# A change to a kernel

A Trainium2 kernel in raw Bass. Each change is traced through the code before it is run; then its result is given, and at the end why.

## The inputs

From the reference program:

~~~python
kernel_name = 'mk_xattn_ffn_d4_seqx_r8_f6d955'
~~~

The reference program's inputs, by name, type and shape:

~~~text
x: float32 [4, 512, 128]
ctx_1024: float32 [4, 32, 128]
mask_Bx1xS2_if1: int32 [4, 1, 32]
mask_BxSxS2_if1: int32 [4, 512, 32]
L0_xattn_Wq: float32 [128, 128]
L0_xattn_Wk: float32 [128, 128]
L0_xattn_Wv: float32 [128, 128]
L0_xattn_Wo: float32 [128, 128]
L0_ffn_gate_w: float32 [128, 8]
L0_ffn_fc_w: float32 [8, 128, 512]
L0_ffn_proj_w: float32 [8, 512, 128]
L1_xattn_Wq: float32 [128, 128]
L1_xattn_bq: float32 [128]
L1_xattn_Wk: float32 [128, 128]
L1_xattn_bk: float32 [128]
L1_xattn_Wv: float32 [128, 128]
L1_xattn_bv: float32 [128]
L1_ffn_Wr: float32 [128, 8]
L1_ffn_br: float32 [8]
L1_ffn_W1: float32 [8, 128, 256]
L1_ffn_b1: float32 [8, 256]
L1_ffn_W2: float32 [8, 256, 128]
L1_ffn_b2: float32 [8, 128]
L2_xattn_Wq: float32 [128, 1024]
L2_xattn_Wkv: float32 [128, 2048]
L2_xattn_Wout: float32 [1024, 128]
L2_xattn_bout: float32 [128]
L2_ffn_w1: float32 [512, 128]
L2_ffn_conv_w: float32 [512, 1, 3]
L2_ffn_conv_b: float32 [512]
L2_ffn_w2: float32 [128, 512]
L3_xattn_Wq: float32 [128, 128]
L3_xattn_bq: float32 [128]
L3_xattn_Wk: float32 [128, 128]
L3_xattn_bk: float32 [128]
L3_xattn_Wv: float32 [128, 128]
L3_xattn_bv: float32 [128]
L3_xattn_Wo: float32 [128, 128]
L3_xattn_bo: float32 [128]
L3_ffn_w_gate: float32 [128, 8]
L3_ffn_w_gate_up: float32 [8, 128, 1024]
L3_ffn_w_down: float32 [8, 512, 128]
~~~

## The kernel

This version passes the check below. Parts that the changes do not touch are left out, as marked.

~~~python
from contextlib import ExitStack
import concourse.bass as bass
from concourse import mybir
F32 = mybir.dt.float32
F32R = mybir.dt.float32r
BF16 = mybir.dt.bfloat16
I32 = mybir.dt.int32
ACT = mybir.ActivationFunctionType
ALU = mybir.AluOpType
AX = mybir.AxisListType
P = 128
B, S, D = 4, 512, 128
# ... lines 13 to 16 left out
TILES = B * S // P
BT = S // P
GROUPS = 2
GT = TILES // GROUPS
# ... lines 21 to 55 left out
def build(nc, p0, p1, p3, cols, rows, bias, x, mask0, mask3, fc0, pj0, fc1, pj1, fc3, pj3,
          wkv, wq2, wout2, w1t, w2t, cw, out):
    ctx = ExitStack()
    with ctx:
        def sb(name, shape, dt):
            return ctx.enter_context(nc.sbuf_tensor(name, shape, dt))
        def sem(name):
            return ctx.enter_context(nc.semaphore(name))
# ... lines 64 to 69 left out
        bank = [ctx.enter_context(nc.psum_tensor(f"bank{i}", [P, 512], F32)) for i in range(8)]
# ... lines 71 to 73 left out
        ones_bf = sb("ones_bf", [P, P], BF16)
# ... lines 75 to 130 left out
        both = sb("both", [P, GROUPS, GT, E], BF16)
# ... lines 132 to 220 left out
        zscale = sb("zscale", [P, 2], F32)
        zinv = sb("zinv", [P, TILES], F32)
        in_w0, in_mask0 = (
            sem(n) for n in ("in_w0", "in_mask0"))
        in_x = [sem(f"in_x{g}") for g in range(GROUPS)]
        in_raw = [sem(f"in_raw{i}") for i in range(RAW)]
        zeroed, const_ready, pool_chain, dve_chain = (
            sem(n) for n in ("zeroed", "const_ready", "pool_chain", "dve_chain"))
        zeros_ready, xn_ready = (
            sem(n) for n in ("zeros_ready", "xn_ready"))
        setup_mm, setup_evac, m_evac, ctx4_ready, mrow_ready = (
            sem(n) for n in ("setup_mm", "setup_evac", "m_evac", "ctx4_ready", "mrow_ready"))
        xt_mm, xt_ready = (
            sem(n) for n in ("xt_mm", "xt_ready"))
        s_mm, s_sub, s_exp, pt_mm, pt_ready = (
            sem(n) for n in ("s_mm", "s_sub", "s_exp", "pt_mm", "pt_ready"))
        o_mm, o_norm, ot_mm, ot_ready, wo_mm, x_added = (
            sem(n) for n in ("o_mm", "o_norm", "ot_mm", "ot_ready", "wo_mm", "x_added"))
        lg_mm, both_ready, rank_mm, routed, dl_ready, ex_ready = (
            sem(n) for n in ("lg_mm", "both_ready", "rank_mm", "routed", "dl_ready", "ex_ready"))
        scattered = [sem(f"scattered{g}") for g in range(GROUPS)]
        y_stored = [sem(f"y_stored{i}") for i in range(RING)]
        gathered = [[sem(f"gathered{g}{k}") for k in range(TOPK)] for g in range(GROUPS)]
        x_loaded = [sem(f"x_loaded{i}") for i in range(RING)]
        w_split = sem("w_split")
        ex_t, ex_xh, ex_xl, ex_up, ex_act = (
            sem(n) for n in ("ex_t", "ex_xh", "ex_xl", "ex_up", "ex_act"))
        ex_ht, ex_hh, ex_hl, ex_dn, ex_y = (
            sem(n) for n in ("ex_ht", "ex_hh", "ex_hl", "ex_dn", "ex_y"))
        stored = sem("stored")
        in_w1, in_w3, in_col, in_row, in_bias, in_rows, in_mask3, in_l2, in_ff2 = (
            sem(n) for n in ("in_w1", "in_w3", "in_col", "in_row", "in_bias", "in_rows", "in_mask3", "in_l2", "in_ff2"))
        s1_mm, s1_evac, s2_mm, s2_evac, s2_act, r_mm, r_evac = (
            sem(n) for n in ("s1_mm", "s1_evac", "s2_mm", "s2_evac", "s2_act", "r_mm", "r_evac"))
        a1_s, a1_sub, a1_exp, a1_p, a1_pt, a1_ptc, a1_o, a1_added = (
            sem(n) for n in ("a1_s", "a1_sub", "a1_exp", "a1_p", "a1_pt", "a1_ptc", "a1_o", "a1_added"))
        x2_n, x2_t, x2_xl, x2_q, x2_m, x2_e, x2_o, x2_ot, x2_otc, x2_y, x2_yc, x2_mm, x2_added = (
            sem(n) for n in ("x2_n", "x2_t", "x2_xl", "x2_q", "x2_m", "x2_e", "x2_o", "x2_ot", "x2_otc", "x2_y", "x2_yc",
                             "x2_mm", "x2_added"))
        fs_sum, fs_mm, fs_ready = (sem(n) for n in ("fs_sum", "fs_mm", "fs_ready"))
        f2_xq, f2_xt, f2_xh, f2_xl, f2_h, f2_z, f2_zq, f2_qt, f2_qtc, f2_dn, f2_added = (
            sem(n) for n in ("f2_xq", "f2_xt", "f2_xh", "f2_xl", "f2_h", "f2_z", "f2_zq", "f2_qt", "f2_qtc",
                             "f2_dn", "f2_added"))
        ex_mul = sem("ex_mul")
        experts_known = sem("experts_known")
# ... lines 266 to 271 stand in the diff
        bias1 = bias_rows[:, 0:E * 256].rearrange("i (e f) -> i e f", e=E)
        bias2 = bias_rows[:, E * 256:].rearrange("i (e f) -> i e f", e=E)
        bias_flat = bias_dram.rearrange("i p c -> i (p c)")
        oT = wkv_s[:, INNER:2 * INNER].rearrange("p (c r) -> p c r", c=IC)
        kq = wkv_s[:, 0:INNER]
        zq = w1_s[:, :].bitcast(BF16).rearrange("p (i f) -> p i f", i=2)
        def y_banks_of(layer):
            return [bank[7]] if layer["up"] > layer["f"] else [bank[7], bank[3]]
        block = ctx.enter_context(nc.Block())
        @block.sync
        def _(sp):
            x_v = x.rearrange("(g t p) d -> g p t d", g=GROUPS, p=P)
            sp.dma_start(X[:, 0:GT, :], x_v[0]).then_inc(in_x[0], 16)
            sp.dma_start(w0[:, :], p0).then_inc(in_w0, 16)
            sp.dma_start(mask0_i[:, :, :], mask0).then_inc(in_mask0, 16)
            sp.dma_start(X[:, GT:TILES, :], x_v[1]).then_inc(in_x[1], 16)
            sp.dma_start(bias_s[:, :], bias).then_inc(in_bias, 16)
            sp.dma_start(col[:, :], cols).then_inc(in_col, 16)
            sp.dma_start(row[:, :], rows).then_inc(in_row, 16)
            sp.dma_start(w1[:, :], p1).then_inc(in_w1, 16)
            sp.dma_start(w3[:, :], p3).then_inc(in_w3, 16)
            def load_weights(n0, matrices):
                for i, (src, width) in enumerate(matrices):
                    n = n0 + i
                    if n >= RAW:
                        sp.wait_ge(w_split, n - RAW + 1)
                    dst = raw[:, n % RAW, 0:width]
                    if src.shape[0] != P:
                        src = src.rearrange("(c p) d -> p c d", p=P)
                        dst = dst.rearrange("p (c d) -> p c d", d=D)
                    sp.dma_start(dst, src).then_inc(in_raw[n % RAW], 16)
            sp.wait_ge(zeros_ready, 1)
            for g in range(GROUPS):
                sp.dma_start(xs_tiles[g].rearrange("t p d -> p t d"),
                             zeros[:, :].unsqueeze(1).broadcast_to([P, NT, D])).then_inc(zeroed, 16)
            load_weights(0, [(w[e], 512) for e in range(E) for w in (fc0, pj0)])
            def experts(layer):
                base = layer * SLOTS
                def load(g, t, s):
                    sp.dma_start(xrow[s][:, :],
                                 xs_tiles[g][bass.ds(t - g * NT, 1)].rearrange("a p d -> p (a d)")).then_inc(x_loaded[s], 16)
                def store(g, t, s):
                    sp.wait_ge(ex_y, t + base + 1)
                    sp.dma_start(ys_tiles[g][bass.ds(t - g * NT, 1)].rearrange("a p d -> p (a d)"),
                                 Y[:, s, :]).then_inc(y_stored[s], 16)
# ... lines 317 to 322 left out
                sp.wait_ge(scattered[0], 16 * TOPK * GT * (layer + 1))
                if layer:
# ... lines 325 to 330 left out
                while t < SLOTS:
                    ends = [e for e in (NT, NT + LAG, SLOTS) if e > t]
                    rounds = (ends[0] - t) // RING if t % RING == 0 else 0
                    if t == NT:
                        sp.wait_ge(scattered[1], 16 * TOPK * GT * (layer + 1))
# ... lines 336 to 380 left out
        def _(pool):
# ... lines 382 to 387 left out
            pool.sem_inc(zeros_ready, 1)
# ... lines 389 to 392 left out
            pool.memset(ones_bf[:, :], 1.0)
# ... lines 394 to 396 left out
            pool.memset(head_mask[:, :], 1.0)
            link(pool.memset(chunk_mask[:, :], 1.0))
            link(pool.affine_select(out=head_mask[:, :], in_=head_mask[:, :], compare_op=ALU.is_ge, fill=0.0,
                                    base=0, pattern=[[-DK, H]], channel_multiplier=1))
            link(pool.affine_select(out=head_mask[:, :], in_=head_mask[:, :], compare_op=ALU.is_ge, fill=0.0,
                                    base=DK - 1, pattern=[[DK, H]], channel_multiplier=-1))
            link(pool.affine_select(out=chunk_mask[:, :], in_=chunk_mask[:, :], compare_op=ALU.is_ge, fill=0.0,
                                    base=0, pattern=[[-K, HPC]], channel_multiplier=1))
            link(pool.affine_select(out=chunk_mask[:, :], in_=chunk_mask[:, :], compare_op=ALU.is_ge, fill=0.0,
                                    base=K - 1, pattern=[[K, HPC]], channel_multiplier=-1))
            link(pool.affine_select(out=before_bf[:, :], in_=ones_bf[:, :], compare_op=ALU.is_ge, fill=0.0,
                                    base=-1, pattern=[[1, P]], channel_multiplier=-1))
            bm = batch_mask[:, :].rearrange("p (b k) -> p b k", b=B)
            link(pool.affine_select(out=bm, in_=bm, compare_op=ALU.is_ge, fill=0.0,
                                    base=0, pattern=[[-K, B], [0, K]], channel_multiplier=1))
            link(pool.affine_select(out=bm, in_=bm, compare_op=ALU.is_ge, fill=0.0,
                                    base=K - 1, pattern=[[K, B], [0, K]], channel_multiplier=-1))
            link(pool.affine_select(out=late[:, :], in_=late[:, :], compare_op=ALU.is_ge, fill=0.0,
                                    base=-K, pattern=[[0, 1]], channel_multiplier=1))
            pool.iota(expert_i[:, :], [[-1, E]], base=E, channel_multiplier=0)
            pool.iota(tile_i[:, :, :], [[1, NT], [0, E]], base=0, channel_multiplier=0).then_inc(const_ready, 1)
            pool.wait_ge(const_ready, 1)
            pool.tensor_copy(prefer[:, :], expert_i[:, :])
            pool.tensor_copy(tile_no[:, :, :], tile_i[:, :, :])
            pool.tensor_copy(ident_bf[:, :], ident[:, :])
            for scan in (inc_a[:, :], inc_b[:, :], ahead_a[:, :, :, :], ahead_b[:, :, :, :]):
                ins = pool.memset(scan, 0.0)
            link(ins)
            pool.sem_inc(const_ready, 1)
            def split(n0, matrices):
                for i, dst in enumerate(matrices):
                    n = n0 + i
                    src = raw[:, n % RAW, 0:dst.shape[2]]
                    pool.wait_ge(in_raw[n % RAW], 16 * (n // RAW + 1))
                    link(pool.tensor_copy(dst[:, 0, :], src))
                    pool.tensor_tensor(dst[:, 1, :], src, dst[:, 0, :].bitcast(F32),
                                       ALU.subtract).then_inc(w_split, 1)
            def scatter(r):
                g = r % GROUPS
                if r == 0:
                    pool.wait_ge(zeroed, 16 * GROUPS)
                pool.wait_ge(routed, r + 1)
                for k in range(TOPK):
                    for j in range(GT):
                        t = g * GT + j
# ... lines 442 to 447 stand in the diff
                    pool.wait_ge(y_stored[i], 16 * (m // GROUPS * uses(SLOTS, i) + uses((g + 1) * NT, i)))
                for k, dst in enumerate((XNR[:, g * GT:(g + 1) * GT, :], YG[g][:, :, :])):
                    for j in range(GT):
                        t = g * GT + j
                        pool.indirect_dma_start(
                            out=dst[:, j, :], out_offset=None, in_=ys_dram[g],
                            in_offset=bass.IndirectOffsetOnAxis(ap=slot_i[:, k, t:t + 1], axis=0)).then_inc(gathered[g][k], 16)
            split(0, [w[:, e, :, :] for e in range(E) for w in (WA, WB)])
            w1_halves = [WC[:, e, :, c:c + 256] for e in range(E) for c in (0, 256)]
            split(N_W1, w1_halves[:-RAW])
            scatter(0)
            scatter(1)
            split(N_W3 - RAW, w1_halves[-RAW:])
            link(pool.memset(score_rows[:, :, :], 0.0))
            pool.affine_select(out=score_rows[:, :, :].rearrange("p b (h k) -> p (b h) k", h=H),
                               in_=score_rows[:, :, :].rearrange("p b (h k) -> p (b h) k", h=H),
                               compare_op=ALU.not_equal, fill=1.0, base=-PARTS, pattern=[[0, B * H], [-1, K]],
                               channel_multiplier=1).then_inc(sel_ready, 1)
            gather(0)
            gather(1)
            scatter(2)
            scatter(3)
            gather(2)
            gather(3)
            pool.wait_ge(ex_dn, 2 * SLOTS)
            split(N_W3, [WC[:, e, :, :] for e in range(E)])
            pool.wait_ge(x2_added, 1)
            split(N_D3, [WB[:, e, :, :] for e in range(E)])
            pool.wait_ge(f2_added, TILES)
            split(N_U3, [WA[:, e, :, :] for e in range(E)])
            scatter(4)
            scatter(5)
            gather(4)
            gather(5)
        @block.scalar
        def _(act):
            def evac_xt(n, batches=range(B)):
                for q in batches:
                    act.wait_ge(xt_mm, turn_of(n, q) + 1)
                    act.activation(XT[:, q * BT:(q + 1) * BT, :], bank[4 + q][:, :].rearrange("p (t c) -> p t c", c=P),
                                   ACT.Copy).then_inc(xt_ready, 1)
            def setup(i):
                for b in range(B):
                    act.wait_ge(setup_mm, i * (B + 2) + 2 + b)
# ... lines 492 to 510 left out
            def experts(layer):
                L = MOE[layer]
                f = L["f"]
                nc_f = f // P
                base = layer * SLOTS
# ... lines 516 to 625 left out
        def _(dve):
# ... lines 627 to 666 left out
            def mask_row():
                dve.wait_ge(in_mask0, 16)
                dve.tensor_scalar(mrow, mask0_i[:, :, :].unsqueeze(2).broadcast_to([1, B, H, K]),
# ... lines 670 to 678 left out
            def keys(i):
# ... lines 680 to 683 left out
                else:
# ... lines 685 to 687 left out
                    dve.tensor_copy(bq_cols[:, :, :].rearrange("p a b -> p (a b)")[:, 0::B + 1], bq3.broadcast_to([P, B]))
                    link(dve.tensor_scalar(kT[:, :, :], kps, bk3, None, ALU.add))
                for b in range(B):
                    dve.tensor_tensor(kbd[:, b, :, :], kT[:, b, :].unsqueeze(1).broadcast_to([P, H, K]),
                                      head_mask[:, :].unsqueeze(2).broadcast_to([P, H, K]), ALU.mult).then_inc(setup_evac, 1)
# ... lines 693 to 696 left out
            def values(i):
                dve.wait_ge(setup_mm, (i + 1) * (B + 2))
                for b in range(B):
                    v = bank[3][:, b * P:(b + 1) * P].rearrange("p (c h d) -> p c h d", c=HC, h=HPC)
                    dve.tensor_tensor(VB[:, b, :, 0:HPC * DK].rearrange("p c (h d) -> p c h d", h=HPC), v,
                                      chunk_mask[:, :].unsqueeze(1).unsqueeze(3).broadcast_to([P, HC, HPC, DK]), ALU.mult)
                    ins = dve.tensor_copy(VB[:, b, :, HPC * DK:VW], chunk_mask[:, :].unsqueeze(1).broadcast_to([P, HC, HPC]))
                ins.then_inc(setup_evac, 1)
            def attention(a):
                for s in range(TILES + 6):
                    if s < TILES:
# ... lines 708 to 710 left out
                        dve.tensor_tensor(PR[:, s % 2, :].rearrange("p (h k) -> p h k", h=H), sc,
                                          smax[:, s % 2, :].unsqueeze(2).broadcast_to([P, H, K]),
# ... lines 713 to 723 left out
                    if 0 <= j < TILES:
# ... lines 725 to 727 left out
                        dve.tensor_tensor(ON[:, j % 2, :].rearrange("p (c h d) -> p c h d", c=HC, h=HPC),
                                          o[:, :, 0:HPC * DK].rearrange("p c (h d) -> p c h d", h=HPC),
                                          rsum[:, j % 2, :].rearrange("p (c h) -> p c h", c=HC).unsqueeze(3)
                                          .broadcast_to([P, HC, HPC, DK]), ALU.mult).then_inc(o_norm, 1)
# ... lines 732 to 740 left out
            def router(layer, g):
                r = layer * GROUPS + g
# ... lines 743 to 746 left out
                if layer == 1:
                    link(dve.tensor_tensor(lg[:, :, :], logits, br_all[:, :].unsqueeze(1).broadcast_to(flat), ALU.add))
                else:
                    link(dve.tensor_copy(lg[:, :, :], logits))
                pref = prefer[:, :].unsqueeze(1).broadcast_to(flat)
                def first_of_max(src, mx, onehot):
                    link(dve.tensor_reduce(mx[:, :], src, AX.X, ALU.max))
                    link(dve.tensor_tensor(cand[:, :, :], src, mx[:, :].unsqueeze(2).broadcast_to(flat), ALU.is_equal))
                    link(dve.tensor_tensor(cand[:, :, :], cand[:, :, :], pref, ALU.mult))
                    link(dve.tensor_reduce(c1[:, :], cand[:, :, :], AX.X, ALU.max))
                    link(dve.tensor_tensor(onehot[:, :, :], cand[:, :, :], c1[:, :].unsqueeze(2).broadcast_to(flat),
# ... lines 758 to 768 left out
                dve.tensor_tensor(dl[:, :, :], lg[:, :, :], m1[:, :].unsqueeze(2).broadcast_to(flat), ALU.subtract)
                dve.tensor_tensor(de[:, :], m2[:, :], m1[:, :], ALU.subtract).then_inc(dl_ready, 1)
                dve.wait_ge(rank_mm, r + 1)
                rank, count = bank[2 * g + 1][:, 0:GT * E], bank[2 * g + 1][:, GT * E:(GT + 1) * E]
                link(dve.tensor_scalar(cnt[:, :], count, 1.0 / P, (P - 1) / P - 0.5 + 0.5 / P, ALU.mult, ALU.add))
# ... lines 774 to 780 left out
                link(dve.tensor_tensor(place[:, :, :], rank.rearrange("p (t e) -> p t e", e=E),
                                       start_f[:, :].unsqueeze(1).broadcast_to(flat), ALU.add))
# ... lines 783 to 787 left out
                link(dve.tensor_tensor(le[:, :, :], tile_no[:, :, :],
                                       inc_a[0:1, PAD:].unsqueeze(1).broadcast_to(tiles), ALU.is_ge))
# ... lines 790 to 802 left out
            def experts(layer):
                L = MOE[layer]
                f = L["f"]
                nc_f = f // P
                base = layer * SLOTS
# ... lines 808 to 819 left out
                def y_copy(t, s, turn):
                    if layer or not isinstance(turn, int) or turn:
                        dve.wait_ge(y_stored[s], 16 * (layer * uses(SLOTS, s)) + 16 * turn)
# ... lines 823 to 863 left out
            def setup1():
                dve.wait_ge(in_col, 16)
                dve.wait_ge(s1_mm, 1)
                dve.tensor_scalar(kT[:, :, :], bank[6][:, 0:P].rearrange("p (b k) -> p b k", b=B), bk1, None,
                                  ALU.add).then_inc(s1_evac, 1)
# ... lines 869 to 873 left out
                dve.sem_inc(s1_evac, 1)
            def attention1_softmax(g):
# ... lines 876 to 880 left out
                link(dve.tensor_tensor(PR[:, 1, columns].rearrange("p (b t k) -> p b t k", b=GB, t=BT),
                                       bank[0][:, columns].rearrange("p (b t k) -> p b t k", b=GB, t=BT),
                                       r1[:, g * GB:(g + 1) * GB, :].unsqueeze(2).broadcast_to([P, GB, BT, K]), ALU.add))
                link(dve.tensor_reduce(top, pr, AX.X, ALU.max))
                dve.tensor_tensor(sc, pr, top.unsqueeze(2).broadcast_to([P, GT, K]), ALU.subtract).then_inc(a1_sub, 1)
# ... lines 886 to 890 left out
                dve.tensor_tensor(pr, sc, total.unsqueeze(2).broadcast_to([P, GT, K]), ALU.mult).then_inc(a1_p, 1)
            def attention1_add(g):
                batches = range(g * GB, (g + 1) * GB)
                for b in batches:
                    dve.wait_ge(a1_o, b + 1)
                    xv = X[:, b * BT:(b + 1) * BT, :]
                    dve.tensor_tensor(xv, xv, bank[4 + b][:, :].rearrange("p (t d) -> p t d", d=D),
                                      ALU.add).then_inc(a1_added, 1)
                dve.wait_ge(a1_added, batches[-1] + 1)
# ... lines 900 to 905 left out
            def quantise_x(first, count):
                def of_batches(a):
                    return a.rearrange("p (b t) d -> p b t d", b=B)[:, :, first:first + count, :]
                tiles = [b * BT + i for b in range(B) for i in range(first, first + count)]
# ... lines 910 to 926 left out
                for j, t in enumerate(tiles):
                    dve.tensor_scalar(XQ[:, t, :], XQ[:, t, :], ROUND, qinv[:, j:j + 1], ALU.subtract, ALU.mult).then_inc(f2_xq, 1)
            def xattn2():
# ... lines 930 to 945 left out
                link(dve.tensor_tensor(e16[:, :, :], e16[:, :, :],
                                       sum16[:, :].unsqueeze(1).broadcast_to([P, 2, HL]), ALU.mult))
# ... lines 948 to 950 left out
                dve.tensor_tensor(heads(attn2[:, :]), heads(vall[:, :]),
                                  s16[:, :].unsqueeze(2).broadcast_to([P, HL, DL]), ALU.mult)
                link(dve.tensor_tensor(heads(kq), heads(vsum[:, :]),
                                       e16[:, 1, :].unsqueeze(2).broadcast_to([P, HL, DL]), ALU.mult))
                dve.tensor_tensor(attn2[:, :], attn2[:, :], kq, ALU.add).then_inc(x2_o, 1)
                for b in range(B):
                    t = b * BT
                    dve.tensor_tensor(X[:, t + 1:t + BT, :], X[:, t + 1:t + BT, :],
                                      U[:, b, :].unsqueeze(1).broadcast_to([P, BT - 1, D]), ALU.add)
# ... lines 960 to 992 left out
            def ffn2():
# ... lines 994 to 1015 left out
                def add(p):
                    dve.wait_ge(f2_dn, p + 1)
                    for i in (2 * p, 2 * p + 1):
                        dve.scalar_tensor_tensor(out=X[:, i, :], in0=bank[7][:, i % 2 * D:(i % 2 + 1) * D], scalar=zinv[:, i:i + 1],
                                                 in1=X[:, i, :], op0=ALU.mult, op1=ALU.add).then_inc(f2_added, 1)
# ... lines 1021 to 1026 left out
                for p in range(TILES // 2 + 2):
# ... lines 1028 to 1037 left out
                    if p >= 3:
                        dve.wait_ge(f2_added, 2 * p - 4)
                        pair_stats(p - 3)
                dve.wait_ge(f2_added, TILES)
# ... lines 1042 to 1051 left out
            dve.tensor_copy(ctx4[:, :, :, :], ctxT.rearrange("p (b k) -> p b k", b=B).unsqueeze(2)
                            .broadcast_to([P, B, HPC, K])).then_inc(ctx4_ready, 1)
            dve.wait_ge(in_x[1], 16)
            for t in half(1):
                ins = dve.bn_stats(stats[:, t, :], X[:, t, :])
            link(ins)
            ln_aggregate(everything)
            mask_row()
            ln_rstd(TILES)
            ln_scale(everything, XNR[:, :, :], xn_ready)
            values(0)
            split_biases()
            attention(0)
            dve.wait_ge(const_ready, 2)
            for g in range(GROUPS):
                router(0, g)
            setup1()
            experts(0)
            XN0, XN1 = XNR[:, 0:GT, :], XNR[:, GT:TILES, :]
            combine(0)
            layer_norm(half(0), XN0, xn_ready)
            weight_sums()
            attention1_softmax(0)
            combine(1)
            attention1_add(0)
            layer_norm(everything, XNR[:, :, :], xn_ready)
            router(1, 0)
            attention1_softmax(1)
            attention1_add(1)
            layer_norm(half(1), XN1, xn_ready)
            router(1, 1)
            experts(1)
            combine(GROUPS)
            keys(1)
            mean_value()
            masked_result()
            dve.wait_ge(s2_evac, 2)
            split_taps()
            combine(GROUPS + 1)
            xattn2()
            ffn2()
            attention(1)
            for g in range(GROUPS):
                router(2, g)
            experts(2)
            for g in range(GROUPS):
# ... lines 1098 to 1103 stand in the diff
                ev = i * (B + 1)
                for b in range(B):
                    batch_keys = kbd[:, b, :, :].rearrange("p h k -> p (h k)")
                    pe.wait_ge(setup_evac, ev + b + 1)
                    if b >= 2:
                        pe.wait_ge(m_evac, i * B + b - 1)
                    pe.matmul(bank[1 + b % 2][:, :], wq, batch_keys, start=True, stop=True).then_inc(setup_mm, 1)
                    if i:
                        ins = pe.matmul(bank[4][0:B, :], bq_cols[:, b, :], batch_keys, start=(b == 0), stop=(b == B - 1))
                        if b == B - 1:
                            ins.then_inc(r_mm, 1)
                pe.wait_ge(ctx4_ready, 1)
                for b in range(B):
                    dst = bank[3][:, b * P:(b + 1) * P]
                    ins = pe.matmul(dst, ctx4[:, b, :, :].rearrange("p h k -> p (h k)"), wv, start=True, stop=(i == 0))
                    if i:
                        ins = pe.matmul(dst, ones_row[:, :], bv3, start=False, stop=True)
                ins.then_inc(setup_mm, 1)
            def setup1():
                pe.wait_ge(in_w1, 16)
                pe.wait_ge(in_col, 16)
                pe.wait_ge(in_row, 16)
                pe.matmul(bank[6][:, 0:P], wk1, ctxT, start=True, stop=True).then_inc(s1_mm, 1)
                pe.wait_ge(s1_evac, 1)
                keys = kT[:, :, :].rearrange("p b k -> p (b k)")
                pe.matmul(bank[4][:, 0:P], wq1, keys, start=True, stop=True).then_inc(s1_mm, 1)
                pe.matmul(bank[5][:, 0:P], bq1.broadcast_to([P, P]), keys, start=True, stop=True)
                pe.matmul(bank[5][:, P:P + E], ones_row[:, :], br1, start=True, stop=True).then_inc(s1_mm, 1)
                for b in range(B):
                    dst = bank[7][0:K, b * D:(b + 1) * D]
                    pe.matmul(dst, ctxT[:, b * K:(b + 1) * K], wv1, start=True, stop=False)
                    ins = pe.matmul(dst, ones_row[:, 0:K], bv1, start=False, stop=True)
                ins.then_inc(s1_mm, 1)
            def attention1_scores(n, g):
                if g == 1:
                    pe.wait_ge(fs_read, 1)
                for j in range(g * GT, (g + 1) * GT):
                    b = j // BT
                    pe.wait_ge(xt_ready, turn_of(n, b) + 1)
                    ins = pe.matmul(bank[0][:, j * K:(j + 1) * K], XT[:, j, :], M1[:, b, :], start=True, stop=True)
                ins.then_inc(a1_s, 1)
            def attention1_values(g):
                batches = range(g * GB, (g + 1) * GB)
                pe.wait_ge(a1_p, g + 1)
# ... lines 1148 to 1178 left out
            def masked_result():
                pe.wait_ge(s2_evac, 1)
                for b in range(B):
                    dst = bank[5][:, b * D:(b + 1) * D]
                    pe.matmul(dst, ident[:, b * K:b * K + 1].broadcast_to([P, P]), vo[:, :], start=True, stop=False)
# ... lines 1184 to 1211 left out
                ins.then_inc(x2_mm, 1)
            def taps():
                pe.wait_ge(in_ff2, 64)
                for j in range(TAPS):
                    ins = pe.matmul(bank[1 + j][:, :], ident[0:TAPS, j:j + 1].broadcast_to([TAPS, P]), cw_s[:, :],
                                    start=True, stop=True)
                ins.then_inc(fs_taps, 1)
            def means():
                pe.wait_ge(fs_sum, 1)
                pe.matmul(bank[0][:, GT * K:GT * K + 2], ones_f[:, :], wmean[:, 0, 0:2], start=True, stop=True).then_inc(fs_mm, 1)
            def ffn2():
                def turn_x(b):
                    if b:
                        pe.wait_ge(f2_xl, b)
                    pe.wait_ge(f2_xq, TILES - B + b + 1)
                    for j in range(BT):
                        ins = pe.transpose(bank[6][:, j * P:(j + 1) * P], XQ[:, b * BT + j, :], ident[:, :])
                    ins.then_inc(f2_xt, 1)
                def up(i):
                    b, at = i // BT, i % BT * P
                    pe.wait_ge(f2_xl, b + 1)
                    if i >= 4:
                        pe.wait_ge(f2_z, i - 3)
                    dst = bank[i % 4][:, :]
                    for j in range(TAPS):
                        for k, (v, w) in enumerate(((xqh, w1c_h), (xqh, w1c_l), (xql, w1c_h))):
                            pe.matmul(dst, v[:, b % 2, at + j:at + j + P], w[:, j, :], start=(j == 0 and k == 0), stop=False)
                    pe.matmul(dst, ones_bf[0:PARTS, :], cb[:, :], start=False, stop=True).then_inc(f2_h, 1)
                def turn(i):
                    pe.wait_ge(f2_zq, i + 1)
                    if i >= 2:
                        pe.wait_ge(f2_qtc, i - 1)
                    zb = bank[4 + i % 2][:, 0:F2 // 2].bitcast(BF16)
                    for c in range(F2C):
                        ins = pe.transpose(zb[:, c * P:(c + 1) * P], zq[:, i % 2, c * P:(c + 1) * P], ident_bf[:, :])
                    ins.then_inc(f2_qt, 1)
                def down(p):
                    if p:
                        pe.wait_ge(f2_added, 2 * p)
                    for i in (2 * p, 2 * p + 1):
                        pe.wait_ge(f2_qtc, i + 1)
                        for c in range(F2C):
                            ins = pe.matmul(bank[7][:, i % 2 * D:(i % 2 + 1) * D], zqT[:, i % 2, c, :], w2q[:, c, :],
                                            start=(c == 0), stop=(c == F2C - 1))
# ... lines 1256 to 1261 stand in the diff
                        turn_x(p // 2 + 1)
                    if p < TILES // 2:
                        up(2 * p)
                    if p >= 2:
                        down(p - 2)
                    if p < TILES // 2:
                        up(2 * p + 1)
                    if 1 <= p <= TILES // 2:
                        turn(2 * p - 2)
                        turn(2 * p - 1)
            def transposes(n, batches=range(B)):
                for q in batches:
                    for j in range(BT):
                        pe.wait_ge(xn_ready, turn_of(n, q) * BT + j + 1)
                        ins = pe.transpose(bank[4 + q][:, j * P:(j + 1) * P], XNR[:, q * BT + j, :], ident[:, :])
                    ins.then_inc(xt_mm, 1)
            def attention(a, n):
                def tokens_out(q):
                    pe.wait_ge(xt_ready, turn_of(n, q) + 1)
                def scores(s):
                    b = s // BT
                    tokens_out(b)
                    if s >= 2:
                        pe.wait_ge(s_sub, a * TILES + s - 1)
                    pe.matmul(bank[s % 2][:, :], XT[:, s, :], M[:, b, :], start=True, stop=False)
                    if a == 0:
                        ins = pe.matmul(bank[s % 2][:, :], ones_row_bf[:, :], mrow[:, b, :, :].rearrange("p h k -> p (h k)"),
                                        start=False, stop=True)
                    else:
                        ins = pe.matmul(bank[s % 2][:, :], mfill[:, s * P:(s + 1) * P], score_rows[:, b, :], start=False, stop=True)
# ... lines 1292 to 1297 stand in the diff
                        pe.wait_ge(setup_evac, (a + 1) * (B + 1))
                    if 0 <= j < TILES:
                        pe.wait_ge(s_exp, a * TILES + j + 1)
                        if j >= 2:
                            pe.wait_ge(pt_ready, a * TILES + j - 1)
                        for c in range(HC):
                            ins = pe.transpose(bank[2 + j % 2][:, c * P:(c + 1) * P], PR[:, j % 2, c * P:(c + 1) * P], ident[:, :])
                        ins.then_inc(pt_mm, 1)
                    j = s - 2
                    if 0 <= j < TILES:
                        b = j // BT
                        pe.wait_ge(pt_ready, a * TILES + j + 1)
                        if j < 2:
                            tokens_out(j)
                        else:
                            pe.wait_ge(o_norm, a * TILES + j - 1)
                        for c in range(HC):
                            ins = pe.matmul(bank[4 + j % 2][:, c * VW:(c + 1) * VW], PT[:, j % 2, c, :], VB[:, b, c, :],
                                            start=True, stop=True)
                        ins.then_inc(o_mm, 1)
                    if s + 1 < TILES:
                        scores(s + 1)
                    j = s - 3
                    if 0 <= j < TILES:
                        pe.wait_ge(o_norm, a * TILES + j + 1)
                        if j:
                            pe.wait_ge(ot_ready, a * TILES + j)
                        else:
                            tokens_out(2)
                        pe.transpose(bank[6][:, 0:P], ON[:, j % 2, :], ident[:, :]).then_inc(ot_mm, 1)
                    j = s - 4
                    if 0 <= j < TILES:
                        pe.wait_ge(ot_ready, a * TILES + j + 1)
                        if j:
                            pe.wait_ge(x_added, a * TILES + j)
                        else:
                            tokens_out(3)
                        if a == 0:
                            ins = pe.matmul(bank[7][:, 0:D], OT[:, j % 2, :], wo0, start=True, stop=True)
                        else:
                            pe.matmul(bank[7][:, 0:D], OT[:, j % 2, :], wo3, start=True, stop=False)
                            ins = pe.matmul(bank[7][:, 0:D], ones_bf[0:PARTS, :], bo_rows[:, :], start=False, stop=True)
                        ins.then_inc(wo_mm, 1)
            def logits(n, g, gate_w):
                transposes(n, range(g * GB, (g + 1) * GB))
# ... lines 1343 to 1347 left out
            def ranks(layer, g):
                pe.wait_ge(both_ready, layer * GROUPS + g + 1)
                rank, count = bank[2 * g + 1][:, 0:GT * E], bank[2 * g + 1][:, GT * E:(GT + 1) * E]
                pe.matmul(rank, before_bf[:, :], both[:, g, :, :].rearrange("p t e -> p (t e)"), start=True, stop=False)
                pe.matmul(rank, ones_bf[:, :], ahead_a[:, g, PAD - 1:-1, :].rearrange("p t e -> p (t e)"),
                          start=False, stop=True)
                pe.matmul(count, ones_bf[:, :], ahead_a[:, g, PAD + GT - 1, :], start=True, stop=True).then_inc(rank_mm, 1)
            def router(layer, n, gate_w):
                for g in range(GROUPS):
                    logits(n, g, gate_w)
                for g in range(GROUPS):
                    ranks(layer, g)
            def experts(layer, up, dn):
                L = MOE[layer]
                f, fu = L["f"], L["up"]
                nc_f = f // P
                base = layer * SLOTS
                y_banks = y_banks_of(L)
                def tr_x(t, s4, turn):
                    pe.wait_ge(x_loaded[s4], 16 * (layer * uses(SLOTS, s4)) + 16 * (turn + 1))
                    if layer or not isinstance(t, int) or t:
                        pe.wait_ge(ex_xl, t + base)
                    pe.transpose(bank[6][:, 0:P], xrow[s4][:, :], ident[:, :]).then_inc(ex_t, 1)
                def up_mm(t, s, e, waited=False):
                    if not waited:
                        pe.wait_ge(ex_xl, t + base + 1)
                    for k in range(fu // f):
                        wh, wl = (up[k][:, bass.ds(e, 1), i, 0:f].rearrange("p a f -> p (a f)") for i in range(2))
                        dst = bank[2 * k + s][:, 0:f]
                        pe.matmul(dst, xh[s][:, :], wh, start=True, stop=False)
                        pe.matmul(dst, xh[s][:, :], wl, start=False, stop=False)
                        ins = pe.matmul(dst, xl[s][:, :], wh, start=False, stop=not L["bias"])
                        if L["bias"]:
                            ins = pe.matmul(dst, ones_bf[0:PARTS, :], bias1[:, bass.ds(e, 1), :].rearrange("p a f -> p (a f)"),
                                            start=False, stop=True)
                    ins.then_inc(ex_up, 1)
                def tr_h(t, s):
                    if fu > f:
                        pe.wait_ge(ex_mul, t + 1)
                    else:
                        pe.wait_ge(ex_act, t + base + 1)
                    for c in range(nc_f):
                        ins = pe.transpose(bank[4 + s][:, c * P:(c + 1) * P], hb[s][:, c * P:(c + 1) * P], ident[:, :])
                    ins.then_inc(ex_ht, 1)
                def dn_mm(t, s, e):
                    pe.wait_ge(ex_hl, t + base + 1)
                    if layer or not isinstance(t, int) or t >= len(y_banks):
                        pe.wait_ge(ex_y, t + (base + 1 - len(y_banks)))
                    y = y_banks[s % len(y_banks)][:, 0:2 * D]
                    for c in range(nc_f):
                        w = dn[:, bass.ds(e, 1), :, c * P:(c + 1) * P].rearrange("p a k d -> p (a k) d")
                        pe.matmul(y, hh[s][:, c, :], w, start=(c == 0), stop=False, skip_group_check=True)
                        ins = pe.matmul(y, hl[s][:, c, :], w, start=False, stop=(c == nc_f - 1), skip_group_check=True)
                    if L["bias"]:
                        ins = pe.matmul(y[:, 0:D], ones_bf[0:PARTS, :], bias2[:, bass.ds(e, 1), :].rearrange("p a f -> p (a f)"),
                                        start=False, stop=True, skip_group_check=True)
                    ins.then_inc(ex_dn, 1)
                def experts_of(t, count):
                    _, values = nc.values_load_multi_w_load_instructions(
                        eid_i[0:1, bass.ds(t, count)], engines=[mybir.EngineType.PE], min_val=0, max_val=E - 1,
# ... lines 1408 to 1413 stand in the diff
                up_mm(0, 0, e0)
                tr_x(2, 2, 0)
                up_mm(1, 1, e1)
                tr_h(0, 0)
                def step(i, u, ids):
                    t = RING * i + u
                    tr_x(t + 3, (u + 3) % RING, i + (u + 3) // RING)
                    up_mm(t + 2, u % 2, ids[u + 2], waited=True)
                    tr_h(t + 1, (u + 1) % 2)
                    dn_mm(t, u % 2, ids[u])
                ids = experts_of(0, RING + 2)
                for u in range(RING):
                    step(0, u, ids)
                with pe.Fori(1, ROUNDS) as i:
                    ids = experts_of(RING * i, RING + 2)
                    for u in range(RING):
                        step(i, u, ids)
                ids = experts_of(ROUNDS * RING, SLOTS - ROUNDS * RING)
                for u in range(STEPS % RING):
                    step(ROUNDS, u, ids)
                up_mm(SLOTS - 1, (SLOTS - 1) % 2, ids[-1])
                tr_h(SLOTS - 2, (SLOTS - 2) % 2)
                dn_mm(SLOTS - 3, (SLOTS - 3) % 2, ids[-3])
                tr_h(SLOTS - 1, (SLOTS - 1) % 2)
                dn_mm(SLOTS - 2, (SLOTS - 2) % 2, ids[-2])
                dn_mm(SLOTS - 1, (SLOTS - 1) % 2, ids[-1])
            pe.wait_ge(const_ready, 1)
            pe.wait_ge(in_w0, 16)
            keys(wk0)
            setup(0, wq0, wv0)
            transposes(0)
            pe.wait_ge(mrow_ready, 1)
            attention(0, 0)
            router(0, 1, gate0)
            setup1()
            pe.wait_ge(w_split, 2 * E)
            experts(0, [WA], WB)
            taps()
            pe.wait_ge(s1_evac, 2)
            transposes(2, range(GB))
            means()
            attention1_scores(2, 0)
            attention1_values(0)
            logits(3, 0, gate1)
            transposes(2, range(GB, B))
            ranks(1, 0)
            attention1_scores(2, 1)
            attention1_values(1)
            logits(3, 1, gate1)
            ranks(1, 1)
            pe.wait_ge(in_rows, 32)
            pe.wait_ge(w_split, 4 * E)
            experts(1, [WC[:, :, :, 0:256]], WC[:, :, :, 256:512])
            pe.wait_ge(in_w3, 16)
            keys(wk3)
            setup2()
            masked_result()
# ... lines 1471 to 1476 stand in the diff
            attention(1, 4)
            router(2, 5, gate3)
            pe.wait_ge(w_split, 7 * E)
            experts(2, [WC, WA], WB)
def kernel(**inputs):
    import numpy as _np
    import concourse.bacc as _bacc
    from concourse import mybir as _mybir
    from concourse.bass_utils import run_bass_kernel_spmd as _run
    a = {k: _np.asarray(v) for k, v in inputs.items()}
    ctxT = a["ctx_1024"].reshape(-1, 128).T
    columns = [a[k][:, None] for k in ("L1_xattn_bq", "L1_xattn_bk", "L3_xattn_bq", "L3_xattn_bk")]
    arrays = {
        "p0": _np.concatenate([ctxT, a["L0_xattn_Wk"].T, a["L0_xattn_Wq"], a["L0_xattn_Wv"].T, a["L0_xattn_Wo"].T,
                               a["L0_ffn_gate_w"]], axis=1),
        "p1": _np.concatenate([a["L1_xattn_Wk"].T, a["L1_xattn_Wq"], a["L1_xattn_Wv"].T, a["L1_ffn_Wr"]], axis=1),
        "p3": _np.concatenate([a["L3_xattn_Wk"], a["L3_xattn_Wq"].T, a["L3_xattn_Wv"], a["L3_xattn_Wo"],
                               a["L3_ffn_w_gate"]], axis=1),
        "cols": _np.concatenate(columns, axis=1),
        "rows": _np.concatenate([a["L1_xattn_bv"], a["L3_xattn_bv"], a["L2_xattn_bout"],
                                 a["L1_ffn_br"]])[None],
        "bias": _np.concatenate([a["L1_ffn_b1"].reshape(-1), a["L1_ffn_b2"].reshape(-1),
                                 a["L2_ffn_conv_b"], a["L3_xattn_bo"]]).reshape(128, -1),
        "x": a["x"].reshape(-1, 128),
        "mask0": a["mask_Bx1xS2_if1"].reshape(1, 4, 32),
        "mask3": a["mask_BxSxS2_if1"].reshape(-1, 32).T,
        "fc0": a["L0_ffn_fc_w"],
        "pj0": a["L0_ffn_proj_w"],
        "fc1": a["L1_ffn_W1"],
        "pj1": a["L1_ffn_W2"],
        "fc3": a["L3_ffn_w_gate_up"],
        "pj3": a["L3_ffn_w_down"],
        "wkv": a["L2_xattn_Wkv"],
        "wq2": a["L2_xattn_Wq"],
        "wout2": a["L2_xattn_Wout"],
        "w1t": a["L2_ffn_w1"].T,
        "w2t": a["L2_ffn_w2"].T,
        "cw": a["L2_ffn_conv_w"][:, 0, :].T,
    }
    nc = _bacc.Bacc("TRN2", target_bir_lowering=False, num_devices=1)
    args, maps = [], {}
    for name, v in arrays.items():
        v = _np.ascontiguousarray(v)
        maps[f"in_{name}_dram"] = v
# ... lines 1521 to 1525 left out
~~~

## The check

Each version is built for the chip and then run in the instruction-level simulator with its race detector on. The run must end, and the outputs must be finite and agree with the reference within bounds. A version can fail by a data race, a semaphore race, a deadlock, NaN or inf, wrong values, a read of memory that it has not written, or a refusal by the build. The simulator fills memory that was never written with NaN and refuses most reads of bytes that still belong to an earlier tile.

## Change 1, to the kernel above

~~~diff
--- before.py
+++ after.py
@@ -266,6 +266,7 @@
         bias_split, bias_out, rows_out, in_key_rows, sel_ready, fs_read, fs_taps = (
             sem(n) for n in ("bias_split", "bias_out", "rows_out", "in_key_rows", "sel_ready", "fs_read", "fs_taps"))
         combined = sem("combined")
+        scatter_half = sem("scatter_half")
         N_W1, N_W3 = 2 * E, 4 * E
         N_D3, N_U3 = N_W3 + E, N_W3 + 2 * E
         mask3_i = XNR[0:PARTS + K, :, :].rearrange("p t d -> p (t d)").bitcast(I32)
@@ -442,6 +443,8 @@
                         pool.indirect_dma_start(
                             out=xs_dram[g], out_offset=bass.IndirectOffsetOnAxis(ap=slot_i[:, k, t:t + 1], axis=0),
                             in_=XNR[:, t, :], in_offset=None).then_inc(scattered[g], 16)
+                    if k == 0 and r in (0, 4):
+                        pool.sem_inc(scatter_half, 1)
             def gather(m):
                 g = m % GROUPS
                 for i in range(RING):
@@ -1098,6 +1101,10 @@
                 combine(2 * GROUPS + g)
         @block.tensor
         def _(pe):
+            def warm(count):
+                for _ in range(count):
+                    pe.matmul(bank[7][:, :], ones_bf[:, :], ones_bf[:, :].unsqueeze(1).broadcast_to([P, 4, P]),
+                              start=True, stop=True)
             def keys(wk):
                 pe.matmul(bank[0][:, 0:P], wk, ctxT, start=True, stop=True).then_inc(setup_mm, 1)
             def setup(i, wq, wv):
@@ -1256,6 +1263,8 @@
                     ins.then_inc(f2_dn, 1)
                 pe.wait_ge(fs_ready, 1)
                 pe.wait_ge(const_ready, 2)
+                pe.wait_ge(f2_xq, TILES - B)
+                warm(30)
                 turn_x(0)
                 for p in range(TILES // 2 + 2):
                     if p % 2 == 0 and p // 2 + 1 < B:
@@ -1292,6 +1301,8 @@
                     ins.then_inc(s_mm, 1)
                 pe.wait_ge(m_evac, (a + 1) * B)
                 scores(0)
+                tokens_out(3)
+                warm(18)
                 for s in range(TILES + 5):
                     j = s - 1
                     if j == 0:
@@ -1408,6 +1419,9 @@
                         skip_runtime_bounds_check_because="the numbers are clamped where they are made", bass_reorder=False)
                     return values
                 pe.wait_ge(experts_known, GROUPS * (layer + 1))
+                if layer != 1:
+                    pe.wait_ge(scatter_half, layer // 2 + 1)
+                warm(20)
                 e0, e1 = experts_of(0, 2)
                 tr_x(0, 0, 0)
                 tr_x(1, 1, 0)
@@ -1471,6 +1485,8 @@
             setup(1, wq3, wv3)
             xattn2()
             ffn2()
+            pe.wait_ge(f2_added, TILES)
+            warm(20)
             transposes(4)
             pe.wait_ge(in_key_rows, 16)
             pe.wait_ge(mrow_ready, 2)
~~~

### Trace

1. Hunks in order.
- Semaphore `scatter_half` is added.
- Pool `scatter(r)`: `pool.sem_inc(scatter_half, 1)` after the k=0 DMAs for r=0 and r=4.
- PE helper `warm(count)`: bf16 matmuls of `ones_bf` into all 512 columns of `bank[7]`, start and stop both set, no increment.
- PE `ffn2`: wait `f2_xq` >= TILES - B = 12, then `warm(30)`.
- PE `attention`: `tokens_out(3)`, then `warm(18)` after `scores(0)`.
- PE `experts`: for layers 0 and 2 a wait on `scatter_half` (1, 2), then `warm(20)` in all three layers.
- PE after `ffn2()`: wait `f2_added` >= 16, then `warm(20)`.

2. Are the operands legal? The stationary operand is [128,128] bf16. The moving operand is `ones_bf[:, :].unsqueeze(1).broadcast_to([P, 4, P])`, 512 columns with a zero step. The output is [128,512] fp32, exactly one 2 KiB bank. A three-dimensional moving operand against a two-dimensional output also occurs in `dn_mm`, where `w` is [P, 2, D] and `y` is [P, 2D]. The Trainium skill's PSUM page limits one matmul output to one bank, which holds here. The values are finite sums of 128.

3. Who writes `ones_bf`? Pool runs `pool.memset(ones_bf[:, :], 1.0)`, later reads it in the linked `before_bf` select, and then raises `const_ready` at `tile_i`. PE begins with `pe.wait_ge(const_ready, 1)` and every warm call is later. The body of `link` is left out; the existing PE uses of `ones_bf` rest on the same ordering. No later write to `ones_bf` is printed.

4. `scatter_half` counts. GROUPS=2, so r runs over 0..5. The increment at r=0 gives 1 and at r=4 gives 2. PE waits 0//2+1 = 1 in layer 0 and 2//2+1 = 2 in layer 2. Only Pool increments it, in program order. Can PE block Pool? `scatter(0)` needs `zeroed` 32 and `routed` 1; `scatter(4)` needs `routed` 5 and comes after splits that need `ex_dn`, `x2_added` and `f2_added` 16, all produced before experts(2). PE has issued `ranks` for both groups before it waits. No cycle. The increment is sequencer-only and of the k=0 DMAs proves only that they were issued, but PE uses it for no data: `tr_x` still waits `x_loaded`.

5. Warm in `attention`. Could `bank[7]` still hold batch 3's transposed tokens? ACT reads it in `evac_xt`, `bank[4 + q]` with q=3, then increments `xt_ready`. `tokens_out(3)` waits `turn_of(n, 3) + 1`, which is after that read. The first real use of the bank is at s=4, `pe.matmul(bank[7][:, 0:D], OT..., start=True`. It overwrites columns 0..127, and PE matmuls complete in order. The `wo_mm` reader on DVE starts only after that matmul. Does the earlier wait deadlock? All four transposes were issued before `attention`, and `scores(0)` has already released `s_mm`; the ACT calling order is left out, but its evacuation needs only `xt_mm`. This closes for both a=0 and a=1.

6. Warm after `ffn2()`. The last bank-7 readers are DVE `add(p)`, two tiles each for p=0..7, 16 increments in all. `pe.wait_ge(f2_added, TILES)` waits for all 16. PE has issued every `down(p)` by then, p=7 coming on trip 9, so DVE can finish. The next writer is `transposes(4)`, on PE. This closes.

7. Warm at the start of `ffn2`. `quantise_x(first, count)` handles `count` tiles in each of the four batches, so 12 increments come before the last four. Completion of those DVE instructions follows earlier DVE bank reads. Might `x2_mm`'s result sit in bank 7 and be read after increment 12? Its PE lines and the DVE reader are left out, so this remains undecided and carries no weight.

8. Warm in experts(1). On bank 7 before it are batch 3 of `attention1_values`, read by DVE as `bank[4 + b]`, then the batch-3 transposes of `logits(3, 1, gate1)`. Those transposes wait for `xn_ready`, issued by DVE after `attention1_add(1)`. ACT evacuates them. The logits body is left out, but it consumes XT, and `experts_known` >= 4 follows a router that needs those logits. This closes through the chain evacuation, `lg_mm`, router, `experts_known`. Experts(2) has the same chain after its router.

9. Warm in experts(0). PE order is `router(0, 1, gate0)`, `setup1()`, `pe.wait_ge(w_split, 2 * E)`, `experts(0, ...)`. Thus the last bank-7 writer is not the router but `setup1`: for b=0..3, `dst = bank[7][0:K, b * D:(b + 1) * D]`, with K=32. This fills partitions 0..31, columns 0..511, with layer 1's value products and ends with the fourth `s1_mm` increment. Those values must be taken out by DVE or ACT, because neither Pool nor DMA reaches PSUM.

10. Does PE wait for that evacuation before the warm matmuls? In `setup1` its only wait on the result side is `pe.wait_ge(s1_evac, 1)`, and DVE gives that increment from the bank-6 copy, before PE even writes bank 7. The second increment is `dve.sem_inc(s1_evac, 1)` at the end of DVE's `setup1`. PE waits for it only after experts(0) and `taps()`: `pe.wait_ge(s1_evac, 2)`.

11. Could another new or old wait imply it? `w_split` >= 2E comes from Pool splits issued before `scatter(0)`. They wait on weight DMAs, not on setup1. `scatter_half` >= 1 needs `routed` >= 1, from group 0's router. `experts_known` >= 2 has its increment in lines left out, but its count of GROUPS per layer matches one per router. DVE's printed order is `router(0, g)` for both groups, then `setup1()`, then `experts(0)`. So DVE can have released all router semaphores while it has not started the evacuation. If ACT evacuates bank 7 instead, no printed PE wait covers ACT after `s1_mm` 4 either.

12. The old first bank-7 write here was `dn_mm(0)`. It waits `ex_hl` >= 1, which depends on expert work that DVE does after `setup1()`. `warm(20)` precedes even `tr_x(0)`, so that protection does not cover it. On one legal schedule the router semaphores are up, PE writes the value products, then at once writes 128.0 over them while DVE is still copying bank 4, 5 or 7. The eight scatter issues of k=0 may delay the warm long enough in practice, but that is timing and not an ordering edge.

13. The result is a PE write against an unsynchronised PSUM read in bank 7, quadrant 0. The PSUM page says that TensorE writing one bank and quadrant while another engine reads it is a collision, whether or not the read wins. If the read loses, layer 1's values become 128 and the output is wrong. The race detector meets the missing order first, in layer 0.

14. Weighing. The attention, post-`ffn2`, layer 1 and layer 2 warms close; the start of `ffn2` stays open on unseen lines. The layer 0 warm lacks an edge to the reader of setup1's bank-7 output. The remaining doubt is that the reader and the `experts_known` increment stand in left-out lines. A data race on bank 7 in layer 0 is the forecast.

Verdict before the run: it fails with a data race (chance of passing: 14 in 100).

### Result

The version failed with a data race.

~~~text
PsumBankConflict: PSUM bank conflict (core 0): DVE READ(bank7) and the earlier PE WRITE(bank7) both use PSUM bank 7, partitions 0-31, and nothing orders them: the earlier instruction is PE instruction #304 and engine DVE is only synchronized with PE instructions through #285.
Prior Instruction I-5456 :  PE Matmult out=[dt.float32@bank7_set:[[512, 128], [1, 512]]] in=[dt.bfloat16@ones_bf_set:[[128, 128], [0, 4], [1, 128]], dt.bfloat16@ones_bf_set:[[128, 128], [1, 128]]] start_tensor_calc=True stop_tensor_calc=True tile_size=(128, 128) tile_position=(0, 0) 
Current Instruction I-3021 : DVE TensorCopy out=[dt.float32@V1_set:[[512, 32], [1, 512]]] in=[dt.float32@bank7_set:[[512, 32], [1, 512]]]  update:S[dve_chain]++1
~~~

## Trying a fix

Steps 9 to 12 found this: DVE I-3021 copies `bank7` into `V1_set`, while PE #304, a `warm(20)` matmul, follows the #285 that DVE has seen. PE must wait for `s1_evac` 2 first; placed before `experts(0, ...)`, the wait touches only layer 0.

~~~diff
--- before.py
+++ after.py
@@ -1462,4 +1462,5 @@
             setup1()
             pe.wait_ge(w_split, 2 * E)
+            pe.wait_ge(s1_evac, 2)
             experts(0, [WA], WB)
             taps()
~~~

PE has issued all four `s1_mm` increments before the new wait, and DVE runs `setup1()` before `experts(0)`, so no cycle appears. The reported copy counts on `dve_chain`, so the closing `sem_inc` likely follows its completion, as the old later wait already assumed. The remaining risk is a second fault hidden by the first: the warm at the start of `ffn2` may meet a bank-7 reader in left-out `xattn2` lines. Chance of passing: 83 in 100.

The patched version passed the check.

The run confirms that ordering the `warm(20)` matmuls of `experts(0)` behind DVE's `setup1()` removes the race; it was not run on a chip. The patch cures the fault, though that `sem_inc` follows the finished copies rests on left-out lines, as the forecast says. It gives up the overlap of those matmuls with the copies. The later `pe.wait_ge(s1_evac, 2)` is now redundant. No run tested the other warm calls alone.

## Why change 1 failed

The deciding rule, from the Trainium skill's PSUM page, is that a TensorE write and another engine's access to one bank and quadrant must be ordered. Before the change PE's first write to bank 7 after `setup1()` was `dn_mm(0, ...)`, held behind `ex_hl`, likely through DVE's `experts(0)`. A chip could be harmed, depending on timing: `PSUM_COLLISION` with wrong data on overlap, or 128 copied as values if the write is fully ahead.

The trace in hindsight. The forecast was right, by the reported cause; steps 9 to 12 decided it and hold. The result settles that DVE is the reader, and it answers step 12's remark that the scatter issues "may delay the warm long enough in practice": in this run the warm write came before the copy.

Step 7 was left open on unseen lines; the patched version keeps that warm with no new wait, and the check accepted it. Steps 8, 11 and 12 rested partly on left-out lines (`logits`, the `experts_known` increment, the `ex_hl` chain). The layer 1 warm that step 8 closed also passed with no added wait.

To carry over. When filler matmuls are added into a PSUM bank, find at each call site every access by another engine to that bank, in the quadrants written, that has to come first, and check that a wait on PE, direct or through other engines, follows it; a semaphore the reader's engine raises before its read does not serve.
